# A change to a kernel

A Trainium2 kernel in Tile. Each change is traced through the code before it is run; then its result is given, and at the end why.

## The inputs

The reference program's inputs, by name, type and shape:

~~~text
x: float32 [2708, 512]
adj: float32 [2708, 2708]
L0_gnn_W: float32 [512, 512]
L0_gnn_b: float32 [512]
L2_gnn_W_sa: float32 [512, 512]
L2_gnn_a_sa: float32 [1, 1024]
L2_gnn_W_gcnb: float32 [512, 512]
L2_gnn_b_gcnb: float32 [512]
L2_gnn_Wa: float32 [1, 1024]
L2_gnn_ba: float32 [1]
L2_gnn_Wb: float32 [1, 1024]
L2_gnn_bb: float32 [1]
L3_gnn_weight: float32 [512, 512]
~~~

## The kernel

This version passes the check below. Parts that the changes do not touch are left out, as marked.

~~~python
from contextlib import ExitStack, contextmanager
import concourse.bass as bass
import concourse.tile as tile
from concourse import mybir
from concourse.masks import make_identity
from concourse._compat import with_exitstack
F32 = mybir.dt.float32
F32R = mybir.dt.float32r
BF16 = mybir.dt.bfloat16
F16 = mybir.dt.float16
I32 = mybir.dt.int32
AF = mybir.ActivationFunctionType
ALU = mybir.AluOpType
AX = mybir.AxisListType
PSUM = bass.MemoryType.PSUM
DRAM = bass.MemoryType.DRAM
P = 128
LN_EPS = 1e-5
HEAD_EPS = 1e-12
SUM_EPS = 1e-5
SLOPE = 0.01
MASKED = 1e30
# ... lines 23 to 26 left out
HALVES = ((0, 0), (3, 4), (3, 3), (2, 3), (2, 2), (2, 3), (2, 2), (2, 2), (2, 2), (2, 2), (2, 2),
          (2, 2), (2, 2), (1, 1), (1, 1), (1, 2), (1, 2), (1, 2), (1, 1), (1, 2), (1, 2), (0, 0))
HALF = 64
# ... lines 30 to 35 left out
def over_partitions(row: bass.AP, n: int):
    return bass.AP(tensor=row.tensor, offset=row.offset, ap=[[0, P], [1, n]])
# ... lines 38 to 56 left out
):
    nc = tc.nc
    N, D = x.shape
    KC = D // P
    NB = -(-N // P)
    W = 2 * P
    NG = -(-N // W)
    CH = 3
# ... lines 65 to 67 left out
    def rows(b: int) -> int:
        return min(P, N - b * P)
# ... lines 70 to 73 left out
    parts = [(j, min(CH, NFULL - j), P) for j in range(0, NFULL, CH)]
# ... lines 75 to 78 left out
    const = ctx.enter_context(tc.tile_pool(name="const", bufs=1))
    feat = ctx.enter_context(tc.tile_pool(name="feat", bufs=1))
    fa_ctx = ctx.enter_context(ExitStack())
    stream = ctx.enter_context(tc.tile_pool(name="stream", bufs=AHEAD + 1))
    work = ctx.enter_context(tc.tile_pool(name="work", bufs=2))
    small = ctx.enter_context(tc.tile_pool(name="small", bufs=4))
    ps_mm = ctx.enter_context(tc.tile_pool(name="ps_mm", bufs=6, space=PSUM))
# ... lines 86 to 90 left out
    ident = const.tile([P, P], F32, name="ident")
# ... lines 92 to 96 left out
    half = const.tile([P, NB], F32, name="half")
# ... lines 98 to 115 left out
    cols = const.tile([P, NB, 6], F32, name="cols")
# ... lines 117 to 136 left out
        ready = {}
        acc = {}
# ... lines 139 to 147 left out
                    b: [ps_mm.tile([P, D], F32, tag="mm", name=f"l{layer}_{n}_{b}") for n in products]
# ... lines 149 to 169 left out
        ps = ps_sm.tile([P, KC, P], dt, tag="sm", name=f"{name}p{b}")
# ... lines 171 to 177 left out
        ps = ps_mm.tile([P, D], F32, tag="mm", name=f"{name}{b}")
# ... lines 179 to 185 left out
            ps = ps_sm.tile([P, KC * P], F32, tag="sm", name=f"{name}{b0_}")
# ... lines 187 to 195 left out
        st = small.tile([P, 6], F32, tag="st", name=f"st_{name}")
        nc.vector.bn_stats(st[:m], t[:m])
        mv = small.tile([P, 2], F32, tag="mv", name=f"mv_{name}")
# ... lines 199 to 207 left out
    with tc.tile_pool(name="pre0", bufs=1) as pre:
# ... lines 209 to 227 left out
        nc.gpsimd.tensor_tensor(head, row_cnt, half, op=ALU.pow)
# ... lines 229 to 242 left out
    with tc.tile_pool(name="l1", bufs=1) as l1:
# ... lines 244 to 248 left out
            inc = l1.tile([P, CH, W], F32, tag="inc", name=f"inc{g}_{part}", bufs=PREP + 2)
# ... lines 250 to 264 left out
    with tc.tile_pool(name="l2", bufs=1) as l2:
        sl_row = l2.tile([P, N], F32, name="sl_row")
        with tc.tile_pool(name="pre2", bufs=1) as pre:
            wsa = pre.tile([P, KC, D], F32, name="wsa")
            weights(wsa, w_sa)
            wg = pre.tile([P, KC, D], F32, name="wg")
# ... lines 271 to 273 left out
            vrows = pre.tile([4 * KC, P], F32, name="vrows")
            nc.scalar.dma_start(vrows[: 2 * KC], wa.rearrange("o (c q) -> (o c) q", q=P))
            nc.scalar.dma_start(vrows[2 * KC :], wb.rearrange("o (c q) -> (o c) q", q=P))
            vec = pre.tile([P, 6, KC], F32, name="vec")
            pv = ps_sm.tile([P, KC * P], F32, tag="sm", name="pv")
# ... lines 279 to 292 left out
                pc = ps_sm.tile([P, KC * P], F32, tag="sm", name=f"pc{b}")
# ... lines 294 to 303 left out
        with tc.tile_pool(name="main2", bufs=2) as main:
# ... lines 305 to 342 left out
            def finish2(b, p_b, p_a):
                m = rows(b)
                g, ib = divmod(b, 2)
                pc = ps_sm.tile([P, KC * P], F32, tag="sm", name=f"ps2_{b}")
                for n, s in enumerate(sums[g]):
                    nc.tensor.matmul(
                        pc[:m, n : n + 1], s[:, ib * P : ib * P + m], ones, start=True, stop=True
                    )
                att = small.tile([P, 4], F32, tag="att", name=f"att{b}")
                nc.vector.tensor_scalar(att[:m, 2:3], pc[:m, 0:1], SUM_EPS, None, op0=ALU.add)
                nc.vector.reciprocal(att[:m, 2:3], att[:m, 2:3])
                nc.vector.tensor_tensor(
                    att[:m, 0:2], pc[:m, 1:3], cols[:m, b, 1:4:2], op=ALU.add
                )
                nc.scalar.activation(att[:m, 0:2], att[:m, 0:2], AF.Sigmoid)
                nc.vector.tensor_tensor(att[:m, 3:4], att[:m, 0:1], att[:m, 2:3], op=ALU.mult)
                t = work.tile([P, D], F32, tag="t", name=f"t2_{b}")
                nc.vector.tensor_scalar(t[:m], bg_row[:m], att[:m, 1:2], None, op0=ALU.mult)
                nc.vector.scalar_tensor_tensor(
                    t[:m], p_b[:m], att[:m, 1:2], t[:m], op0=ALU.mult, op1=ALU.add
                )
                nc.vector.scalar_tensor_tensor(
                    t[:m], p_a[:m], att[:m, 3:4], t[:m], op0=ALU.mult, op1=ALU.add
                )
                nc.scalar.activation(t[:m], t[:m], AF.Sigmoid)
                nc.vector.tensor_tensor(t[:m], t[:m], fb[b][:m], op=ALU.add)
                layernorm(fb[b], t, m, f"2_{b}")
            run_layer(2, ["b", "a"], prep2, finish2)
    fa_ctx.close()
    l3 = ctx.enter_context(tc.tile_pool(name="l3", bufs=1))
    xw = [l3.tile([P, D], F32R, tag=f"xw{b}", name=f"xw{b}") for b in range(NB)]
    with tc.tile_pool(name="pre3", bufs=1) as pre:
# ... lines 375 to 393 left out
        av = a[:r, :nj, :w]
        hi = l3.tile([P, CH, W], F32R, tag="hi", name=f"hi{g}_{part}", bufs=PREP + 2)
        lo = l3.tile([P, CH, W], F32R, tag="lo", name=f"lo{g}_{part}", bufs=PREP + 2)
# ... lines 397 to 412 left out
def sparse_layers(ctx, tc, x, adj, adj_t, w0_t, b0, w_sa, a_sa, w_gcnb, b_gcnb, wa, ba, wb, bb, w3_t,
                  out, over):
    nc = tc.nc
    N, D = x.shape
# ... lines 417 to 423 stand in the diff
        return tuple(range(NB)) if b == 0 else DIRECT.get(b, ())
    def tiles(b: int) -> int:
        return len(direct(b)) + ROOM[b]
    const = ctx.enter_context(tc.tile_pool(name="s_const", bufs=1))
# ... lines 428 to 435 stand in the diff
    ]
    index_of = {
        g[0]: const.tile([P, sum(ROOM[b] for b in g)], I32, tag=f"i{g[0]}", name=f"i{g[0]}")
        for g in GROUPS
    }
    at_of = {b: sum(ROOM[c] for c in g if c < b) for g in GROUPS for b in g}
    index = {
        b: index_of[g[0]][:, at_of[b] : at_of[b] + ROOM[b]] for g in GROUPS for b in g
# ... lines 444 to 450 stand in the diff
    ones = const.tile([P, 1], F32, name="s_ones")
    nc.vector.memset(ones, 1.0)
    sides = const.tile([P, 3], BF16, name="s_sides")
    nc.vector.memset(sides, 1.0)
    nc.vector.memset(sides[HALF:, 0:1], 0.0)
# ... lines 456 to 465 left out
    dia = const.tile([P, NB], F32, name="s_dia")
    dia_own = const.tile([P, NB], F32, name="s_dia_own")
    nc.vector.memset(dia_own, 0.0)
    dia_pos = const.tile([P, NB], F32, name="s_dia_pos")
# ... lines 470 to 484 stand in the diff
    @contextmanager
    def in_order():
        traced = nc.cur_bb.bb.instructions
        last = traced[-1]
# ... lines 489 to 503 left out
        r0, r1 = r[:m, 0, :n], r[:m, 1, :n]
# ... lines 505 to 507 left out
        for step_ in newton_steps(dst, v, r0, r1, n):
# ... lines 509 to 523 left out
        st = small.tile([P, 6], F32, tag="st", name=f"st_{name}")
        nc.vector.bn_stats(st[:m], t[:m])
        mv = small.tile([P, 2], F32, tag="mv", name=f"mv_{name}")
# ... lines 527 to 544 left out
    ps_mm = l01_ps.enter_context(tc.tile_pool(name="s_ps_mm", bufs=2, reuse_waits="tile", space=PSUM))
    l0_ps = ctx.enter_context(ExitStack())
    ps_t = l0_ps.enter_context(
        tc.tile_pool(name="s_ps_t", bufs=1, side="right", reuse_waits="tile", space=PSUM)
    )
    ps_s = l0_ps.enter_context(
        tc.tile_pool(name="s_ps_s", bufs=1, side="right", reuse_waits="tile", space=PSUM)
    )
    with tc.tile_pool(name="s_pre", bufs=1) as pre:
        TM = max(ROOM)
        TS = max(sum(ROOM[b] for b in g) for g in GROUPS)
# ... lines 556 to 582 left out
        zero = pre.tile([P, D], F32, tag="y", name="s_zero", bufs=3)[:, :P]
        nc.vector.memset(zero, 0.0)
        for d in (y_rows, x1_rows, x2_rows, xw_rows):
            z = zero.bitcast(F16)[:, :P] if d is xw_rows else zero
            nc.scalar.dma_start(
# ... lines 588 to 596 stand in the diff
            out=tri, in_=tri, pattern=[[1, P]], compare_op=ALU.is_gt, fill=0.0, base=0,
            channel_multiplier=-1,
# ... lines 599 to 613 left out
        nc.vector.tensor_scalar(off_dia, ident, 0.0, None, op0=ALU.is_equal)
# ... lines 615 to 618 left out
        order = pre.tile([P, TM], F32, name="s_order")
# ... lines 620 to 659 left out
        for mask in masks:
# ... lines 661 to 756 left out
            nc.vector.tensor_copy(base[:, 0, :n], search[g]["before"])
# ... lines 758 to 778 left out
            after = pre.tile([P, TA * P], BF16, tag="after", name=f"after{b0_}", bufs=1)
# ... lines 780 to 854 left out
        sum0 = ps_mm.tile([P, D], F32, tag="sum0", name="l0_0", bufs=1)
# ... lines 856 to 867 left out
            xt = pre.tile([P, KC, P], F32, tag="xt", name=f"xt0_{b}", bufs=2)
# ... lines 869 to 873 left out
            ps = ps_mm.tile([P, D], F32, tag="mm", name=f"y{b}")
# ... lines 875 to 1059 left out
        n_over = pre.tile([1, 1], F32, name="s_n_over")
        nc.vector.tensor_reduce(n_over, most, axis=AX.X, op=ALU.add)
        nc.vector.tensor_copy(over, n_over)
# ... lines 1063 to 1074 stand in the diff
        return f[j] if j else old0
    def span(b: int, i: int):
        t, (nu, nl) = i - len(direct(b)), HALVES[b]
        if 0 <= t < nu:
            return 0, HALF
        return (HALF if t >= ROOM[b] - nl else 0), rows(b)
    def runs_of(b: int, most: int):
        runs = []
        for i in range(tiles(b)):
            if runs and runs[-1][2] == span(b, i) and runs[-1][1] < most:
                i0, n, at = runs.pop()
                runs.append((i0, n + 1, at))
            else:
                runs.append((i, 1, span(b, i)))
        return runs
    def in_turns(b: int):
        kinds = {}
        for i in range(tiles(b)):
            kinds.setdefault(span(b, i), []).append(i)
        whole = kinds.pop((0, rows(b)))
        upper, lower = kinds.get((0, HALF), []), kinds.get((HALF, rows(b)), [])
        turns = []
        for k in range(max(len(upper), len(lower))):
            turns += upper[k : k + 1] + lower[k : k + 1]
        return whole + turns
    def add_tile(ps, b: int, i: int, weights, moving, order):
        r0, r1 = span(b, i)
# ... lines 1102 to 1106 left out
    sum1 = ps_mm.tile([P, D], F32, tag="sum1", name="l1_0", bufs=1)
    with tc.tile_pool(name="s_l0", bufs=10, reuse_waits="tile") as lp:
        a_row = lp.tile([P, 2, D], F32, tag="a_row", name="s_a_row", bufs=1)
        vec = lp.tile([P, 2, KC], F32, tag="vec", name="s_vec", bufs=1)
# ... lines 1111 to 1117 stand in the diff
                )
        def attention_columns(s: int):
# ... lines 1120 to 1136 stand in the diff
            neg = lp.tile([P, D], F32, tag="scr", name=f"s_neg{k}", bufs=1)
            nc.vector.tensor_scalar(neg, w3, 0.0, None, op0=ALU.is_lt)
# ... lines 1139 to 1143 left out
        def grow1(j: int):
            r = rows(j)
            inc = lp.tile([P, P], F32, tag="inc0", name=f"inc0_{j}", bufs=2)
# ... lines 1147 to 1150 left out
            nc.vector.tensor_tensor(inc[:r], inc[:r], a, op=ALU.add)
            nc.tensor.matmul(
                sum1, inc[:r], (f[j] if j else first[1])[:r, :D], start=(not grown1),
                stop=(len(grown1) == NB - 1),
            )
# ... lines 1156 to 1162 stand in the diff
        def several(*actions):
            def act():
# ... lines 1165 to 1177 left out
        for at, b in enumerate(sequence):
# ... lines 1179 to 1189 left out
                        src[i] = lp.tile([P, D], F32, tag="own", name=f"y_own{b}", bufs=1)
# ... lines 1191 to 1193 left out
                ps = ps_mm.tile([P, D], F32, tag="mm", name=f"l0_{b}")
# ... lines 1195 to 1206 left out
            nc.sync.dma_start(x1_rows[b * P : b * P + m, :], old[:m, :D])
            for step_ in between.get(at, []):
                step_()
        for b in sequence[-2:]:
# ... lines 1211 to 1269 stand in the diff
        t = work.tile([P, D], F32, tag="t", name=f"t1_{b}")
        nc.scalar.activation(t[:m], old[:m, :D], AF.Copy, scale=own1[:m, b : b + 1])
        nc.vector.scalar_tensor_tensor(
# ... lines 1273 to 1306 stand in the diff
                nd = len(direct(b))
                order_ = in_turns(b)
                src = {i: features(b, i, first[1]) for i in range(nd)}
                for i in order_:
                    if i >= nd:
# ... lines 1312 to 1322 stand in the diff
                    row = head_row[:, None, b * P + r0 : b * P + r1].to_broadcast(
                        [P, n, r1 - r0]
                    )
                    nc.vector.scalar_tensor_tensor(iv, a, 0.0, row, op0=ALU.is_gt, op1=ALU.mult)
                    nc.vector.tensor_tensor(iv, iv, a, op=ALU.add)
                    for i in range(n):
                        inc_of[i0 + i] = iv[:, i, :]
                for i in order_:
# ... lines 1331 to 1344 stand in the diff
    with tc.tile_pool(name="s_l2o", bufs=1, reuse_waits="tile") as op, \
            tc.tile_pool(name="s_l2", bufs=2, reuse_waits="tile") as lp, \
            tc.tile_pool(name="s_ps_pr", bufs=2, reuse_waits="tile", space=PSUM) as ps_pr, \
# ... lines 1348 to 1470 stand in the diff
            nc.vector.tensor_scalar(att[:m, 1:2], att[:m, 1:2], 1.0, None, op0=ALU.add)
            nc.vector.scalar_tensor_tensor(
                att[:m, 3:4], att[:m, 0:1], 1.0, att[:m, 2:3], op0=ALU.add, op1=ALU.mult
            )
            t = work.tile([P, D], F32, tag="t", name=f"t2_{b}")
            nc.vector.tensor_scalar(t[:m], bg_row[:m], att[:m, 1:2], None, op0=ALU.mult)
            for th, ps in ((t[:m, :H], pg[:m, :H]), (t[:m, H:], pc[:m, 1 : H + 1])):
                nc.vector.scalar_tensor_tensor(
# ... lines 1479 to 1485 stand in the diff
                t[:m], t[:m], 0.5, old[:m, :D], op0=ALU.mult, op1=ALU.add
            )
            layernorm(new[:m, :D], t, m, f"2_{b}", on_pool=True)
            bx = op.tile([P, D], BF16, tag="bx", name=f"bx{b}", bufs=2)
            nc.vector.tensor_scalar(bx[:m], new[:m, :D], 0.0, None, op0=ALU.is_gt)
            st["bx"] = bx
        def sign_product(b: int):
            m = rows(b)
            bx = state.pop(b)["bx"]
            tb = ps_s2.tile([P, KC, P], BF16, tag="sm", name=f"tb{b}")
            for k in range(KC):
# ... lines 1497 to 1503 stand in the diff
                )
            if b == 0:
                nc.scalar.copy(xw0, px)
            xw = op.tile([P, D], F16, tag="xw", name=f"xw{b}", bufs=2)
            nc.scalar.copy(xw[:m], px[:m])
            nc.scalar.dma_start(xw_rows[b * P : b * P + m, :], xw[:m])
        AHEAD2 = 2
# ... lines 1511 to 1542 stand in the diff
            tc.tile_pool(name="s_ps_w", bufs=1, reuse_waits="tile", space=PSUM) as ps_w, \
            tc.tile_pool(name="s_ps_3", bufs=3, reuse_waits="tile", space=PSUM) as ps_3:
# ... lines 1545 to 1548 left out
            p = lp.tile([P, 2, PW], F32R, tag="parts", name=f"p{name}", bufs=4)
# ... lines 1550 to 1569 left out
            st = small.tile([P, 6], F32, tag="st", name=f"st_3_{b}")
# ... lines 1571 to 1597 left out
        whole = [ps_w.tile([P, D], F32, tag=f"w{b}", name=f"l3_{b}") for b in range(WHOLE3)]
# ... lines 1599 to 1620 left out
        for at, b in enumerate(order3):
# ... lines 1622 to 1628 left out
            ps = ps_3.tile([P, D], F32, tag="mm", name=f"l3_{b}")
# ... lines 1630 to 1695 left out
):
# ... lines 1697 to 1717 left out
    for name, a in given.items():
        a = np.ascontiguousarray(a)
        arrays[f"in_{name}_dram"] = a
        args.append(
            nc.dram_tensor(
# ... lines 1723 to 1725 left out
    args.append(nc.dram_tensor("out_dram", x.shape, F32, kind="ExternalOutput").ap())
# ... lines 1727 to 1730 left out
~~~

## The check

Each version is built for the chip and then run in the instruction-level simulator with its race detector on. The run must end, and the outputs must be finite and agree with the reference within bounds. A version can fail by a data race, a semaphore race, a deadlock, NaN or inf, wrong values, a read of memory that it has not written, or a refusal by the build. The simulator fills memory that was never written with NaN and refuses most reads of bytes that still belong to an earlier tile. Tile gives a tile its slot at its first write; tiles of one tag take their slots in the order in which the code first writes them, while other ready work may be reordered; a deadlock over slots is found when the kernel is built.

## Change 1, to the kernel above

~~~diff
--- before.py
+++ after.py
@@ -417,7 +417,8 @@
     KC = D // P
     NB = -(-N // P)
     PAD = N
-    FW = D + 4
+    XW = 2 * D + 2
+    EXTRA = 4
     def rows(b: int) -> int:
         return min(P, N - b * P)
     def direct(b: int):
@@ -428,8 +429,8 @@
     feat = ctx.enter_context(tc.tile_pool(name="s_feat", bufs=1))
     small = ctx.enter_context(tc.tile_pool(name="s_small", bufs=4))
     dram = ctx.enter_context(tc.tile_pool(name="s_dram", bufs=1, space=DRAM))
-    f = [feat.tile([P, FW], F32, tag=f"f{b}", name=f"f{b}") for b in range(NB)]
-    f0_other = feat.tile([P, FW], F32, tag="f0_other", name="f0_other")
+    f = [feat.tile([P, D], F32, tag=f"f{b}", name=f"f{b}") for b in range(NB)]
+    f0_other = feat.tile([P, D], F32, tag="f0_other", name="f0_other")
     first = [f[0], f0_other]
     packed = [feat.tile([P, NB, P], F32, tag="a0", name="a0")] + [
         feat.tile([P, tiles(b), rows(b)], F32, tag=f"a{b}", name=f"a{b}") for b in range(1, NB)
@@ -444,7 +445,7 @@
     }
     y_rows = dram.tile([PAD + P, D], F32, tag="y_rows", name="y_rows")
     x1_rows = dram.tile([PAD + P, D], F32, tag="x1_rows", name="x1_rows")
-    x2_rows = dram.tile([PAD + P, FW], F32, tag="x2_rows", name="x2_rows")
+    x2_rows = dram.tile([PAD + P, XW], F32, tag="x2_rows", name="x2_rows")
     xw_rows = dram.tile([PAD + P, D], F16, tag="xw_rows", name="xw_rows")
     ident = const.tile([P, P], F32, name="s_ident")
     make_identity(nc, ident)
@@ -470,15 +471,13 @@
     own0 = const.tile([P, NB], F32, name="s_own0")
     own1 = const.tile([P, NB], F32, name="s_own1")
     head0_row = const.tile([P, P], F32, name="s_head0_row")
-    vl_row = const.tile([P, D], F32, name="s_vl_row")
-    for t in (*f, f0_other):
-        nc.vector.memset(t[:, D + 1 :], 0.0)
+    cols = const.tile([P, NB, EXTRA], F32, name="s_cols")
     def own_by_itself(b: int) -> bool:
         return b not in direct(b)
     def gathered(pool, dst_w: int, src, b: int, i: int, dtype=F32):
-        t = pool.tile([P, FW if dst_w > D else D], dtype, tag="xg", name=f"xg{b}_{i}")
+        t = pool.tile([P, dst_w], dtype, tag="xg", name=f"xg{b}_{i}")
         nc.gpsimd.indirect_dma_start(
-            out=t[:, :dst_w], out_offset=None, in_=src[:, :],
+            out=t, out_offset=None, in_=src[:, :],
             in_offset=bass.IndirectOffsetOnAxis(ap=index[b][:, i : i + 1], axis=0),
         )
         return t
@@ -588,9 +587,13 @@
                 d[PAD:, :D].rearrange("p (k i) -> p k i", i=P),
                 z[:, None, :].to_broadcast([P, KC, P]),
             )
-        masked = pre.tile([P, FW - D], F32, name="s_masked")
+        nc.scalar.dma_start(
+            x2_rows[PAD:, D : 2 * D].rearrange("p (k i) -> p k i", i=P),
+            zero[:, None, :].to_broadcast([P, KC, P]),
+        )
+        masked = pre.tile([P, XW - 2 * D], F32, name="s_masked")
         nc.vector.memset(masked, MASKED)
-        nc.scalar.dma_start(x2_rows[PAD:, D:], masked)
+        nc.scalar.dma_start(x2_rows[PAD:, 2 * D :], masked)
         tri = pre.tile([P, P], F32, name="s_tri")
         nc.vector.memset(tri, 1.0)
         nc.gpsimd.affine_select(
@@ -1063,12 +1066,11 @@
     l01 = ctx.enter_context(ExitStack())
     heads = l01.enter_context(tc.tile_pool(name="s_heads", bufs=1, reuse_waits="tile"))
     head_row = heads.tile([P, N], F32, name="s_head_row")
+    wsa = heads.tile([P, KC, D + EXTRA], F32, name="s_wsa")
     work = ctx.enter_context(tc.tile_pool(name="s_work", bufs=2, side="right", reuse_waits="tile"))
     w2 = ctx.enter_context(ExitStack())
     wp = w2.enter_context(tc.tile_pool(name="s_w2", bufs=1, side="right", reuse_waits="tile"))
-    wsa = wp.tile([P, KC, D], F32, name="s_wsa")
     bw = wp.tile([P, KC, D], BF16, name="s_bw")
-    vr_row = wp.tile([P, D], F32, name="s_vr_row")
     sequence = [0, 1, NB - 1, *range(2, NB - 1)]
     def features(b: int, i: int, old0):
         j = direct(b)[i]
@@ -1111,7 +1113,7 @@
         b0_row = lp.tile([P, D], F32, tag="b0_row", name="s_b0_row", bufs=1)
         nc.scalar.dma_start(b0_row, over_partitions(b0, D))
         def attention_loads():
-            nc.scalar.dma_start(wsa, w_sa.rearrange("(k p) o -> p k o", p=P))
+            nc.scalar.dma_start(wsa[:, :, :D], w_sa.rearrange("(k p) o -> p k o", p=P))
             for s in range(2):
                 nc.scalar.dma_start(
                     a_row[:, s, :], over_partitions(a_sa[0, s * D : (s + 1) * D], D)
@@ -1120,17 +1122,12 @@
             for k in range(KC):
                 scr = lp.tile([P, D], F32, tag="scr", name=f"scr{s}_{k}", bufs=1)
                 nc.vector.scalar_tensor_tensor(
-                    scr, wsa[:, k, :], 1.0, a_row[:, s, :], op0=ALU.mult, op1=ALU.mult,
+                    scr, wsa[:, k, :D], 1.0, a_row[:, s, :], op0=ALU.mult, op1=ALU.mult,
                     accum_out=vec[:, s, k : k + 1],
                 )
-        def attention_rows():
-            for s, row in enumerate((vl_row, vr_row)):
-                pv = ps_t.tile([P, KC, P], F32, tag="t", name=f"pv{s}")
-                for k in range(KC):
-                    nc.tensor.transpose(
-                        pv[:, k, :], vec[:, s, k : k + 1].to_broadcast([P, P]), ident
-                    )
-                nc.scalar.copy(row.rearrange("p (k i) -> p k i", i=P), pv)
+        def attention_sides():
+            for c, side in enumerate((1, 0)):
+                nc.vector.tensor_copy(wsa[:, :, D + c], vec[:, side, :])
         def signs(k: int):
             w3 = work.tile([P, D], F32, tag="xb", name=f"s_w3_{k}")
             nc.scalar.dma_start(w3, w3_t[k * P : (k + 1) * P, :])
@@ -1156,7 +1153,7 @@
             grown1.append(j)
         between = {
             2: [attention_loads], 4: [lambda: attention_columns(0)],
-            5: [lambda: attention_columns(1)], 6: [attention_rows],
+            5: [lambda: attention_columns(1)], 6: [attention_sides],
             8: [lambda: signs(0)], 10: [lambda: signs(1)], 12: [lambda: signs(2)],
             14: [lambda: signs(3)],
         }
@@ -1211,59 +1208,53 @@
             grow1(b)
     l0_ps.close()
     wp2 = w2.enter_context(tc.tile_pool(name="s_w22", bufs=1, side="right", reuse_waits="tile"))
-    vrows = wp2.tile([2 * KC, P], F32, name="s_vrows")
-    nc.scalar.dma_start(vrows[:KC], wa[0, :D].rearrange("(c q) -> c q", q=P))
-    nc.scalar.dma_start(vrows[KC:], wb[0, :D].rearrange("(c q) -> c q", q=P))
+    vrows = wp2.tile([2 * KC, 2, P], F32, name="s_vrows")
+    for c, lo in enumerate((D, 0)):
+        nc.scalar.dma_start(
+            vrows[:KC, c, :], wa[0, lo : lo + D].rearrange("(c q) -> c q", q=P)
+        )
+        nc.scalar.dma_start(
+            vrows[KC:, c, :], wb[0, lo : lo + D].rearrange("(c q) -> c q", q=P)
+        )
     bab = wp2.tile([P, 2], F32, name="s_bab")
     nc.scalar.dma_start(bab[:, 0:1], over_partitions(ba, 1))
     nc.scalar.dma_start(bab[:, 1:2], over_partitions(bb, 1))
-    own_row = wp2.tile([P, 2, D], F32, name="s_own_row")
-    nc.scalar.dma_start(own_row[:, 0, :], over_partitions(wa[0, D:], D))
-    nc.scalar.dma_start(own_row[:, 1, :], over_partitions(wb[0, D:], D))
     bg_row = wp2.tile([P, D], F32, name="s_bg_row")
     nc.scalar.dma_start(bg_row, over_partitions(b_gcnb, D))
-    wg = wp2.tile([P, KC, D + 2], F32, name="s_wg")
-    nc.scalar.dma_start(wg[:, :, :D], w_gcnb.rearrange("(k p) o -> p k o", p=P))
+    kept = [wp2.tile([P, D + EXTRA], F32, name=f"s_h{b}") for b in range(2)]
     l2_ps = ctx.enter_context(ExitStack())
     ps_acc = l2_ps.enter_context(
-        tc.tile_pool(name="s_ps_acc", bufs=2, side="right", reuse_waits="tile", space=PSUM)
+        tc.tile_pool(name="s_ps_acc", bufs=1, side="right", reuse_waits="tile", space=PSUM)
     )
     state = {}
     def old_new(b: int):
         return (f[b], f[b]) if b else (first[0], first[1])
     def open_block(b: int, pool, ps_pool, tag: str):
         m = rows(b)
-        old, _ = old_new(b)
         own = small.tile([P, 5], F32, tag="own", name=f"own{b}")
-        for c, row in enumerate((vl_row, own_row[:, 0, :], own_row[:, 1, :])):
-            scr = work.tile([P, D], F32, tag="xb", name=f"scr2_{b}_{c}")
-            nc.vector.scalar_tensor_tensor(
-                scr[:m], old[:m, :D], 1.0, row[:m], op0=ALU.mult, op1=ALU.mult,
-                accum_out=own[:m, c : c + 1],
-            )
-        nc.vector.tensor_tensor(own[:m, 1:3], own[:m, 1:3], bab[:m], op=ALU.add)
+        nc.vector.tensor_tensor(own[:m, 1:3], cols[:m, b, 2:4], bab[:m], op=ALU.add)
         slp = ps_pool.tile([P, KC * P], F32, tag=tag, name=f"slp{b}")
-        nc.tensor.transpose(slp[:, :m], own[:m, 0:1].to_broadcast([m, P]), ident[:m, :m])
+        nc.tensor.transpose(slp[:, :m], cols[:m, b, 1:2].to_broadcast([m, P]), ident[:m, :m])
         sl = pool.tile([P, P], F32, tag="sl", name=f"sl{b}")
         nc.vector.tensor_copy(sl[:, :m], slp[:, :m])
         esum = pool.tile([P, P], F32, tag="esum", name=f"esum{b}")
         state[b] = {"own": own, "sl": sl, "esum": esum, "src": {}, "ae": {}, "parts": []}
-    def weights_of(ev, av, sl, a, scores, name: str):
-        n = len(scores)
-        for i, score in enumerate(scores):
-            nc.scalar.activation(ev[:, i, :], sl, AF.Identity, bias=score)
-        nc.vector.scalar_tensor_tensor(ev, ev, SLOPE, ev, op0=ALU.mult, op1=ALU.max)
-        nc.vector.tensor_scalar(av, a, 0.0, MASKED, op0=ALU.is_equal, op1=ALU.mult)
-        nc.vector.tensor_tensor(ev, ev, av, op=ALU.add)
-        nc.scalar.activation(ev, ev, AF.Exp, scale=-1.0)
-    def add_products(b: int, src, ae, r: int, is_first: bool, is_last: bool, at):
-        acc = state[b]["acc"]
-        for k in range(KC):
-            nc.tensor.matmul(
-                acc[:, k, :].rearrange("p (h i) -> p h i", h=2)[:, :, at[0] : at[1]],
-                src[:r, k * P : (k + 1) * P], ae[:r],
-                start=(is_first and k % 2 == 0), stop=(is_last and k % 2 == 1),
-            )
+    banks = [0]
+    def open_sums(b: int):
+        k = banks[0] % 2
+        banks[0] += 1
+        state[b]["sums"] = [
+            ps_acc.tile([P, D], F32, tag=f"{c}{k}", name=f"{c}{b}") for c in ("e", "a")
+        ]
+    def weights_of(e, mask, parts):
+        for ev, _, sl, _, scores in parts:
+            for i, score in enumerate(scores):
+                nc.scalar.activation(ev[:, i, :], sl, AF.Identity, bias=score)
+        nc.vector.scalar_tensor_tensor(e, e, SLOPE, e, op0=ALU.mult, op1=ALU.max)
+        for _, mv, _, a, _ in parts:
+            nc.vector.tensor_scalar(mv, a, 0.0, MASKED, op0=ALU.is_equal, op1=ALU.mult)
+        nc.vector.tensor_tensor(e, e, mask, op=ALU.add)
+        nc.scalar.activation(e, e, AF.Exp, scale=-1.0)
     def finish1(b: int, ps):
         m = rows(b)
         old, new = (f[b], f[b]) if b else (first[1], first[0])
@@ -1273,34 +1264,66 @@
             t[:m], ps[:m], rdeg[:m, b : b + 1], t[:m], op0=ALU.mult, op1=ALU.add
         )
         layernorm(new[:m, :D], t, m, f"1_{b}", on_act=True)
-        nc.vector.scalar_tensor_tensor(
-            t[:m], new[:m, :D], 1.0, vr_row[:m], op0=ALU.mult, op1=ALU.mult,
-            accum_out=new[:m, D : D + 1],
-        )
-        nc.sync.dma_start(x2_rows[b * P : b * P + m, :], new[:m, :])
+        nc.sync.dma_start(x2_rows[b * P : b * P + m, :D], new[:m])
     with tc.tile_pool(name="s_l1", bufs=8, reuse_waits="tile") as lp:
-        pv = ps_mm.tile([P, D], F32, tag="mm", name="pv2")
-        nc.tensor.transpose(pv[:, : 2 * KC], vrows, ident[: 2 * KC, : 2 * KC])
-        nc.vector.tensor_copy(
-            wg[:, :, D:].rearrange("p k t -> p t k"),
-            pv[:, : 2 * KC].rearrange("p (t k) -> p t k", t=2),
-        )
-        def grow2(j: int, n: int):
-            r = rows(j)
-            st = state[0]
-            ae = lp.tile([P, 2, P], F32, tag="ae0", name=f"ae0_{j}", bufs=2)
-            av, ev = ae[:r, 0, :], ae[:r, 1, :]
-            a = packed[0][:r, j, :]
+        def gate_columns(dst, c: int, pool, tag: str):
+            pv = pool.tile([P, D], F32, tag=tag, name=f"pv2_{c}")
+            nc.tensor.transpose(pv[:, : 2 * KC], vrows[:, c, :], ident[: 2 * KC, : 2 * KC])
+            nc.vector.tensor_copy(
+                dst.rearrange("p k t -> p t k"),
+                pv[:, : 2 * KC].rearrange("p (t k) -> p t k", t=2),
+            )
+        gate_columns(wsa[:, :, D + 2 :], 0, ps_mm, "mm")
+        H = D // 2
+        hs = {}
+        def project1(j: int):
+            m = rows(j)
+            pt = ps_mm.tile([P, KC, P], F32, tag="sum0", name=f"xt1p_{j}", bufs=1)
+            for k in range(KC):
+                nc.tensor.transpose(pt[:, k, :m], f[j][:m, k * P : (k + 1) * P], ident[:m, :m])
+            xt = lp.tile([P, KC, P], F32, tag="xt1", name=f"xt1_{j}", bufs=2)
+            nc.scalar.copy(xt[:, :, :m], pt[:, :, :m])
+            p0 = ps_acc.tile([P, D], F32, tag="a1", name=f"h0_{j}")
+            p1 = ps_acc.tile([P, D], F32, tag="e1", name=f"h1_{j}")
+            for ps, w in ((p0[:m, :H], wsa[:, :, :H]), (p1[:m, : H + EXTRA], wsa[:, :, H:])):
+                for k in range(KC):
+                    nc.tensor.matmul(
+                        ps, xt[:, k, :m], w[:, k, :], start=(k == 0), stop=(k == KC - 1)
+                    )
+            h = kept[j] if j < 2 else lp.tile(
+                [P, D + EXTRA], F32, tag="h", name=f"h_{j}", bufs=4
+            )
+            nc.scalar.copy(h[:m, :H], p0[:m, :H])
+            nc.vector.tensor_copy(h[:m, H:], p1[:m, : H + EXTRA])
+            nc.sync.dma_start(x2_rows[j * P : j * P + m, D : 2 * D + 1], h[:m, : D + 1])
+            nc.vector.tensor_copy(cols[:m, j, :], h[:m, D:])
+            hs[j] = h
+        grown2 = []
+        def grow2(js):
+            r, n, st = rows(js[0]), len(js), state[0]
+            e = lp.tile([P, G2, P], F32, tag="e0", name=f"e0_{js[0]}", bufs=2)[:r, :n, :]
+            mask = lp.tile([P, G2, P], F32, tag="mask0", name=f"m0_{js[0]}", bufs=1)[:r, :n, :]
+            a = packed[0][:r, js[0] : js[0] + n, :]
             weights_of(
-                ev[:, None, :], av[:, None, :], st["sl"][:r], a[:, None, :],
-                [f[j][:r, D : D + 1]], f"0_{j}",
-            )
-            nc.scalar.copy(av, a)
-            if n:
-                nc.vector.tensor_tensor(st["esum"][:r], st["esum"][:r], ev, op=ALU.add)
-            else:
-                nc.vector.tensor_copy(st["esum"], ev)
-            add_products(0, f[j], ae, r, n == 0, n == NB - 1, (0, P))
+                e, mask, [(e, mask, st["sl"][:r], a, [cols[:r, j, 0:1] for j in js])]
+            )
+            for i in range(n):
+                if grown2 or i:
+                    nc.vector.tensor_tensor(
+                        st["esum"][:r], st["esum"][:r], e[:, i, :], op=ALU.add
+                    )
+                else:
+                    nc.vector.tensor_copy(st["esum"], e[:, i, :])
+            for i, j in enumerate(js):
+                at = dict(start=(not grown2), stop=(len(grown2) == NB - 1))
+                se, sa = st["sums"]
+                nc.tensor.matmul(se, e[:, i, :], hs.pop(j)[:r, :D], **at)
+                nc.tensor.matmul(sa, a[:, i, :], f[j][:r], **at)
+                grown2.append(j)
+        G2 = 2
+        left = [(0, 1), (NB - 1,)] + [
+            tuple(range(j, min(j + G2, NB - 1))) for j in range(2, NB - 1, G2)
+        ]
         for at, b in enumerate(sequence):
             m = rows(b)
             if b:
@@ -1312,11 +1335,11 @@
                         src[i] = gathered(lp, D, x1_rows, b, i - nd)
                 ps = ps_mm.tile([P, D], F32, tag="mm", name=f"l1_{b}")
                 inc_of = {}
-                for i0, n, (r0, r1) in runs_of(b, 4):
+                for i0, n, (r0, r1) in runs_of(b, 3):
                     a = packed[b][:, i0 : i0 + n, r0:r1]
                     half = r1 - r0 == HALF
                     inc = lp.tile(
-                        [P, 4, HALF if half else P], F32, tag=f"inc{int(half)}",
+                        [P, 3, HALF if half else P], F32, tag=f"inc{int(half)}",
                         name=f"inc{b}_{i0}", bufs=4 if half else 3,
                     )
                     iv = inc[:, :n, : r1 - r0]
@@ -1331,14 +1354,17 @@
                     add_tile(ps, b, i, inc_of[i], src[i][:, :D], order_)
             else:
                 ps = sum1
-            if at > 2:
-                grow2(sequence[at - 3], at - 3)
+            if left and left[0][-1] in sequence[: max(at - 2, 0)]:
+                grow2(left.pop(0))
             finish1(b, ps)
+            if at:
+                project1(sequence[at - 1])
             if at == 1:
                 open_block(0, wp2, ps_mm, "mm")
-                state[0]["acc"] = ps_acc.tile([P, KC, 2 * P], F32, tag="acc", name="acc0")
-        for n in range(NB - 3, NB):
-            grow2(sequence[n], n)
+                open_sums(0)
+        project1(sequence[-1])
+        for js in left:
+            grow2(js)
     l01.close()
     l01_ps.close()
     xw0 = feat.tile([P, D], F32R, tag="xw0", name="xw0")
@@ -1348,123 +1374,181 @@
             tc.tile_pool(name="s_ps_s2", bufs=2, reuse_waits="tile", space=PSUM) as ps_s2:
         ident_b = op.tile([P, P], BF16, name="s_ident_b")
         nc.vector.tensor_copy(ident_b, ident)
+        wg = op.tile([P, KC, D + 2], F32, name="s_wg")
+        nc.scalar.dma_start(wg[:, :, :D], w_gcnb.rearrange("(k p) o -> p k o", p=P))
+        gate_columns(wg[:, :, D:], 1, ps_s2, "sm")
         CH = 3
+        PAIRS = 2
         def parts_of_sums(b: int):
-            return ([None] if own_by_itself(b) else []) + runs_of(b, CH)
+            runs = runs_of(b, CH)
+            whole = [[r] for r in runs if r[2] == (0, rows(b))]
+            nd, (nu, nl) = len(direct(b)), HALVES[b]
+            halves = []
+            for k in range(0, max(nu, nl), PAIRS):
+                halves.append([
+                    (i0 + k, min(PAIRS, n - k), at)
+                    for i0, n, at in (
+                        (nd, nu, (0, HALF)), (tiles(b) - nl, nl, (HALF, rows(b)))
+                    )
+                    if n > k
+                ])
+            return whole + halves
+        def prepare_own(b: int):
+            m, own = rows(b), state[b]["own"]
+            if not own_by_itself(b):
+                return
+            nc.vector.tensor_tensor(
+                own[:m, 3:4], cols[:m, b, 1:2], cols[:m, b, 0:1], op=ALU.add
+            )
+            nc.vector.scalar_tensor_tensor(
+                own[:m, 3:4], own[:m, 3:4], SLOPE, own[:m, 3:4], op0=ALU.mult, op1=ALU.max
+            )
+            nc.scalar.activation(own[:m, 3:4], own[:m, 3:4], AF.Exp, scale=-1.0)
+            nc.vector.scalar_tensor_tensor(
+                own[:m, 4:5], dia_own[:m, b : b + 1], 0.0, own[:m, 3:4],
+                op0=ALU.not_equal, op1=ALU.mult,
+            )
+            h = lp.tile([P, D], F32, tag="h_own", name=f"h_own{b}", bufs=1)
+            nc.sync.dma_start(h[:m], x2_rows[b * P : b * P + m, D : 2 * D])
+            state[b]["h"] = h
         def prepare(b: int, c: int):
-            m = rows(b)
             st = state[b]
-            sl, esum = st["sl"], st["esum"]
-            run = st["parts"][c]
-            if run is None:
-                own = st["own"]
-                ae = lp.tile([P, 2, P], F32, tag="aeo", name=f"aeo{b}", bufs=2)
-                nc.vector.tensor_tensor(
-                    own[:m, 3:4], own[:m, 0:1], f[b][:m, D : D + 1], op=ALU.add
-                )
-                nc.vector.scalar_tensor_tensor(
-                    own[:m, 3:4], own[:m, 3:4], SLOPE, own[:m, 3:4], op0=ALU.mult, op1=ALU.max
-                )
-                nc.scalar.activation(own[:m, 3:4], own[:m, 3:4], AF.Exp, scale=-1.0)
-                nc.vector.scalar_tensor_tensor(
-                    own[:m, 4:5], dia_own[:m, b : b + 1], 0.0, own[:m, 3:4],
-                    op0=ALU.not_equal, op1=ALU.mult,
-                )
-                nc.scalar.activation(
-                    ae[:m, 0, :m], ident[:m, :m], AF.Copy, scale=dia_own[:m, b : b + 1]
-                )
-                if m < P:
-                    nc.vector.memset(esum, 0.0)
-                nc.scalar.activation(esum[:m, :m], ident[:m, :m], AF.Copy, scale=own[:m, 4:5])
-                nc.scalar.copy(ae[:m, 1, :m], esum[:m, :m])
-                st["ae"][c] = ae
-                return
-            i0, n, (r0, r1) = run
+            sl, esum, part = st["sl"], st["esum"], st["parts"][c]
             nd = len(direct(b))
-            for i in range(i0, i0 + n):
-                if i < nd:
-                    st["src"][i] = features(b, i, first[0])
+            width = sum(n * (r1 - r0) for _, n, (r0, r1) in part)
+            e_all = lp.tile([P, CH * P], F32, tag="ae", name=f"ae{b}_{c}", bufs=3)[:, :width]
+            mask = lp.tile([P, CH * P], F32, tag="mask", name=f"mask{b}_{c}", bufs=1)[:, :width]
+            views, at = [], 0
+            for i0, n, (r0, r1) in part:
+                scores = []
+                for i in range(i0, i0 + n):
+                    if i < nd:
+                        j = direct(b)[i]
+                        st["src"][i] = (f[j], kept[j])
+                        scores.append(cols[:, j, 0:1])
+                    else:
+                        g = gathered_2(b, i - nd)
+                        st["src"][i] = (g[:, :D], g[:, D : 2 * D])
+                        scores.append(g[:, 2 * D : 2 * D + 1])
+                w = r1 - r0
+                views.append((
+                    e_all[:, at : at + n * w].rearrange("p (t i) -> p t i", t=n),
+                    mask[:, at : at + n * w].rearrange("p (t i) -> p t i", t=n),
+                    sl[:, r0:r1], packed[b][:, i0 : i0 + n, r0:r1], scores,
+                ))
+                at += n * w
+            weights_of(e_all, mask, views)
+            for (i0, n, (r0, r1)), (ev, *_) in zip(part, views):
+                for i in range(n):
+                    st["ae"][i0 + i] = ev[:, i, :]
+                if c == 0:
+                    nc.vector.tensor_reduce(
+                        esum[:, r0:r1, None], ev.rearrange("p t i -> p i t"), axis=AX.X,
+                        op=ALU.add,
+                    )
+                elif n == 1:
+                    nc.vector.tensor_tensor(
+                        esum[:, r0:r1], esum[:, r0:r1], ev[:, 0, :], op=ALU.add
+                    )
                 else:
-                    st["src"][i] = gathered_2(b, i - nd)
-            a = packed[b][:, i0 : i0 + n, r0:r1]
-            ae = lp.tile([P, CH * 2 * P], F32, tag="ae", name=f"ae{b}_{i0}", bufs=3)
-            ae = ae[:, : n * 2 * (r1 - r0)].rearrange("p (t h i) -> p t h i", t=n, h=2)
-            av, ev = ae[:, :, 0, :], ae[:, :, 1, :]
-            weights_of(
-                ev, av, sl[:, r0:r1], a, [st["src"][i][:, D : D + 1] for i in range(i0, i0 + n)],
-                f"{b}_{i0}",
-            )
-            nc.vector.tensor_copy(av, a)
-            if c == 0:
-                nc.vector.tensor_reduce(
-                    esum[:, :m, None], ev.rearrange("p t i -> p i t"), axis=AX.X, op=ALU.add
-                )
-            elif n == 1:
-                nc.vector.tensor_tensor(
-                    esum[:, r0:r1], esum[:, r0:r1], ev[:, 0, :], op=ALU.add
-                )
-            else:
-                part = lp.tile([P, P], F32, tag="part", name=f"part{b}_{i0}")
-                nc.vector.tensor_reduce(
-                    part[:, r0:r1, None], ev.rearrange("p t i -> p i t"), axis=AX.X, op=ALU.add
-                )
-                nc.vector.tensor_tensor(
-                    esum[:, r0:r1], esum[:, r0:r1], part[:, r0:r1], op=ALU.add
-                )
-            st["ae"][c] = ae
+                    some = lp.tile([P, P], F32, tag="part", name=f"part{b}_{i0}")
+                    nc.vector.tensor_reduce(
+                        some[:, r0:r1, None], ev.rearrange("p t i -> p i t"), axis=AX.X,
+                        op=ALU.add,
+                    )
+                    nc.vector.tensor_tensor(
+                        esum[:, r0:r1], esum[:, r0:r1], some[:, r0:r1], op=ALU.add
+                    )
         def gathered_2(b: int, t: int):
-            g = lp.tile([P, FW], F32, tag="xg", name=f"xg2_{b}_{t}", bufs=7)
+            g = lp.tile([P, XW], F32, tag="xg", name=f"xg2_{b}_{t}", bufs=7)
             nc.gpsimd.indirect_dma_start(
                 out=g, out_offset=None, in_=x2_rows[:, :],
                 in_offset=bass.IndirectOffsetOnAxis(ap=index[b][:, t : t + 1], axis=0),
             )
             return g
         def accumulate(b: int, c: int):
-            m = rows(b)
             st = state[b]
             if c == 0:
-                st["acc"] = ps_acc.tile([P, KC, 2 * P], F32, tag="acc", name=f"acc{b}")
-            ae, run = st["ae"].pop(c), st["parts"][c]
-            last = c == len(st["parts"]) - 1
-            if run is None:
-                add_products(b, f[b], ae[:, :, :m], m, True, last, (0, m))
-                return
-            i0, n, at = run
-            for i in range(n):
-                add_products(
-                    b, st["src"][i0 + i], ae[:, i], P, c == 0 and i == 0, last and i == n - 1, at
-                )
-        H = D // 2
+                open_sums(b)
+            order = in_turns(b)
+            part = st["parts"][c]
+            mine = {i for i0, n, _ in part for i in range(i0, i0 + n)}
+            todo = [i for i in order if i in mine]
+            def products(i: int, which: str):
+                xv, hv = st["src"][i]
+                r0, r1 = span(b, i)
+                ps, weights, moving = (
+                    (st["sums"][0], st["ae"][i], hv[:, :D]) if which == "e"
+                    else (st["sums"][1], packed[b][:, i, r0:r1], xv)
+                )
+                nc.tensor.matmul(
+                    ps[r0:r1], weights, moving, start=(i == order[0]),
+                    stop=all(span(b, k) != (r0, r1) for k in order[order.index(i) + 1 :])
+                    and (r1 - r0 == HALF or all(span(b, k) == (r0, r1) for k in order)),
+                )
+            while todo:
+                i = todo.pop(0)
+                products(i, "e")
+                if todo and span(b, i)[1] == HALF and span(b, todo[0])[0] == HALF:
+                    k = todo.pop(0)
+                    products(k, "a")
+                    products(i, "a")
+                    products(k, "e")
+                else:
+                    products(i, "a")
+        def take_sums(b: int):
+            m, st = rows(b), state[b]
+            x_ = old_new(b)[0]
+            t = lp.tile([P, D], F32, tag="sum_a", name=f"sum_a{b}", bufs=1)
+            if own_by_itself(b):
+                nc.vector.scalar_tensor_tensor(
+                    t[:m], x_[:m], dia_own[:m, b : b + 1], st["sums"][1][:m],
+                    op0=ALU.mult, op1=ALU.add,
+                )
+            else:
+                nc.scalar.copy(t[:m], st["sums"][1][:m])
+            st["a"] = t
+        def transpose2(b: int):
+            m, st = rows(b), state[b]
+            tp = ps_s2.tile([P, KC, P], F32, tag="sm", name=f"tp{b}")
+            for k in range(KC):
+                nc.tensor.transpose(
+                    tp[:, k, :m], st["a"][:m, k * P : (k + 1) * P], ident[:m, :m]
+                )
+            pt = op.tile([P, KC, P], F32, tag="pt", name=f"pt2_{b}", bufs=1)
+            nc.scalar.copy(pt[:, :, :m], tp[:, :, :m])
+            st["pt"] = pt
         def project2(b: int):
             m = rows(b)
             st = state[b]
-            acc = st["acc"]
-            pt = op.tile([P, KC, 2, P], F32, tag="pt", name=f"pt2_{b}", bufs=1)
-            for k in range(0, KC, 2):
-                nc.scalar.copy(
-                    pt[:, k : k + 2, :, :m],
-                    acc[:, k : k + 2, :].rearrange("p k (h i) -> p k h i", h=2)[:, :, :, :m],
-                )
-            pc = ps_s2.tile([P, KC * P], F32, tag="sm", name=f"pc{b}")
+            pt = st["pt"]
+            pc = ps_pr.tile([P, D], F32, tag="pr", name=f"pc{b}")
+            pg = ps_pr.tile([P, D], F32, tag="pr", name=f"pg{b}")
             nc.tensor.matmul(pc[:m, 0:1], st["esum"][:, :m], ones, start=True, stop=True)
-            ph = ps_pr.tile([P, D], F32, tag="pr", name=f"ph{b}")
-            pg = ps_pr.tile([P, D], F32, tag="pr", name=f"pg{b}")
-            for h, ps, w in (
-                (0, pg[:m, :H], wg[:, :, :H]), (0, pc[:m, 1 : H + 3], wg[:, :, H:]),
-                (1, ph[:m], wsa),
-            ):
+            for ps, w in ((pg[:m, :H], wg[:, :, :H]), (pc[:m, 1 : H + 3], wg[:, :, H:])):
                 for k in range(KC):
                     nc.tensor.matmul(
-                        ps, pt[:, k, h, :m], w[:, k, :], start=(k == 0), stop=(k == KC - 1)
-                    )
-            st.update(pc=pc, ph=ph, pg=pg)
+                        ps, pt[:, k, :m], w[:, k, :], start=(k == 0), stop=(k == KC - 1)
+                    )
+            st.update(pc=pc, pg=pg)
         def finish2(b: int):
             m = rows(b)
             st = state[b]
-            own, pc, ph, pg = st["own"], st["pc"], st["ph"], st["pg"]
+            own, pc, pg = st["own"], st["pc"], st["pg"]
             old, new = old_new(b)
             att = small.tile([P, 4], F32, tag="att", name=f"att{b}")
-            nc.vector.tensor_scalar(att[:m, 2:3], pc[:m, 0:1], SUM_EPS, None, op0=ALU.add)
+            part = st["sums"][0]
+            if own_by_itself(b):
+                u = work.tile([P, D], F32, tag="xb", name=f"u{b}")
+                nc.vector.scalar_tensor_tensor(
+                    u[:m], st["h"][:m], own[:m, 4:5], part[:m], op0=ALU.mult, op1=ALU.add
+                )
+                part = u
+                nc.vector.scalar_tensor_tensor(
+                    att[:m, 2:3], pc[:m, 0:1], SUM_EPS, own[:m, 4:5], op0=ALU.add, op1=ALU.add
+                )
+            else:
+                nc.vector.tensor_scalar(att[:m, 2:3], pc[:m, 0:1], SUM_EPS, None, op0=ALU.add)
             nc.vector.reciprocal(att[:m, 2:3], att[:m, 2:3])
             nc.vector.tensor_tensor(att[:m, 0:2], pc[:m, H + 1 : H + 3], own[:m, 1:3], op=ALU.add)
             nc.scalar.activation(att[:m, 0:2], att[:m, 0:2], AF.Tanh, scale=0.5)
@@ -1479,7 +1563,7 @@
                     th, ps, att[:m, 1:2], th, op0=ALU.mult, op1=ALU.add
                 )
             nc.vector.scalar_tensor_tensor(
-                t[:m], ph[:m], att[:m, 3:4], t[:m], op0=ALU.mult, op1=ALU.add
+                t[:m], part[:m], att[:m, 3:4], t[:m], op0=ALU.mult, op1=ALU.add
             )
             nc.scalar.activation(t[:m], t[:m], AF.Tanh, scale=0.25)
             nc.vector.scalar_tensor_tensor(
@@ -1497,7 +1581,7 @@
                 nc.tensor.transpose(tb[:, k, :m], bx[:m, k * P : (k + 1) * P], ident_b[:m, :m])
             xt = op.tile([P, KC, P], BF16, tag="xt3", name=f"xt3_{b}", bufs=2)
             nc.scalar.copy(xt[:, :, :m], tb[:, :, :m])
-            px = ps_pr.tile([P, D], F32, tag="pr", name=f"px{b}")
+            px = ps_s2.tile([P, D], F32, tag="sm", name=f"px{b}")
             for k in range(KC):
                 nc.tensor.matmul(
                     px[:m], xt[:, k, :m], bw[:, k, :], start=(k == 0), stop=(k == KC - 1)
@@ -1511,32 +1595,40 @@
         def open_and_list(b: int):
             open_block(b, lp, ps_s2, "sm")
             state[b]["parts"] = parts_of_sums(b)
+            prepare_own(b)
         order2 = sequence[1:]
         open_and_list(order2[0])
-        ready = 0
+        take_sums(0)
+        ready, two_back, back = 0, None, 0
+        def finish_back(b: int):
+            project2(b)
+            finish2(b)
         for at, b in enumerate(order2):
             nxt = order2[at + 1] if at + 1 < len(order2) else None
             if nxt:
                 open_and_list(nxt)
+            behind = [lambda b=back: transpose2(b), lambda b=back: finish_back(b)]
+            if two_back is not None:
+                behind.append(lambda b=two_back: sign_product(b))
             for c in range(len(state[b]["parts"])):
                 if c >= ready:
                     prepare(b, c)
                 accumulate(b, c)
+                if behind:
+                    behind.pop(0)()
             ready = 0
             if nxt:
                 ready = min(AHEAD2, len(state[nxt]["parts"]))
                 for c in range(ready):
                     prepare(nxt, c)
-            if at == 0:
-                project2(0)
-                finish2(0)
-            else:
-                sign_product(order2[at - 1])
-            project2(b)
-            finish2(b)
-            if at == 0:
-                sign_product(0)
-        sign_product(order2[-1])
+            for step_ in behind:
+                step_()
+            take_sums(b)
+            two_back, back = back, b
+        transpose2(back)
+        finish_back(back)
+        sign_product(two_back)
+        sign_product(back)
     l2_ps.close()
     w2.close()
     with tc.tile_pool(name="s_l3", bufs=11, reuse_waits="tile") as lp, \
~~~

### Trace

1. Hunks in order.
- Constants: `FW = D + 4` becomes `XW = 2 * D + 2`, `EXTRA = 4`.
- `f` and `f0_other` narrow to `[P, D]`, and the memset of `t[:, D + 1 :]` goes. DRAM `x2_rows` widens to XW.
- `cols` [P, NB, 4] is added, `vl_row` and `vr_row` go, and `gathered` writes the whole tile.
- The pad rows of `x2_rows` get zeros in D:2D and MASKED in 2D onwards.
- `wsa` moves to `heads` with D+4 columns, and `attention_sides` fills D and D+1.
- `vrows` becomes [2KC, 2, P], `kept` is added, `own_row` goes and `wg` moves to layer 2.
- `ps_acc` takes tags e0, a0, e1, a1 with one buffer each.
- Layer 1 gains `project1` and a paired `grow2`; runs drop from 4 to 3.
- Layer 2 gets new parts, `prepare_own`, two sums per block, `take_sums`, `transpose2`, a narrower `project2`, and a later `sign_product`.

2. Sizes. `signs(0)` to `signs(3)` give KC = 4 and D = 512, so XW = 1026. `HALVES` has 22 entries, so NB = 22, and `sequence` is 0, 1, 21, 2, ..., 20.

3. PSUM. In layer 1 `ps_mm` holds mm twice, sum0 and sum1, which is 4 banks. `ps_acc` holds four tiles of 512 fp32, 4 banks, so the total is 8. In layer 2 it is 4 + 2 (`ps_pr`) + 2 (`ps_s2`) = 8. The Trainium skill gives 8 banks of 2 KiB, and each new matmul output (512, 256, 260 and 258 columns) stays in one bank.

4. Do the column meanings agree? `enumerate((1, 0))` puts the right vector in column D and the left one in D+1. `gate_columns(wsa[:, :, D + 2 :], 0, ...)` takes `lo = D`, the own halves of wa and wb. `project1` copies `h[:m, D:]` to `cols`, so 0 is the neighbour score, 1 feeds `slp`, and `cols[:m, b, 2:4]` gets `bab`. All four are written before `open_block(0)`, which follows `project1(0)` at at = 1.

5. Could `grow2` take an `h` that is absent or evicted? At at = 4, `sequence[:2]` is [0, 1], so (0, 1) grows; both were projected at at = 1 and 2. At at = 5, (21,) grows, projected at at = 3. Pair (2, 3) waits until at = 7, when `sequence[:5]` holds 3; h2, h3 and h4 are then live, three of four buffers. The last regular pair is (16, 17) at at = 21; after `project1(20)` h18, h19 and h20 are live. `start=(not grown2)` is true once, and `stop` is true at the 22nd append. This closes.

6. Do `project1` and block 0's sums collide? `open_sums(0)` has k = 0 and takes e0 and a0, while `project1` uses a1 and e1. Block 1 then takes e1 and a1. Block 21 takes e0 and a0 at at = 1, after `take_sums(0)` and `finish_back(0)`; the loop `for step_ in behind` empties the list first. No bank is wanted by a tile whose readers come later.

7. `kept` has two entries and `prepare` indexes `kept[j]` for j in `direct(b)`. `DIRECT` is left out, so its contents are not judged. `kept` also passes `name=f"s_h{b}"` with no tag. A shared tag would stall the second tile, but the names differ, and no printed line says how such a pair is keyed.

8. Half-block accumulation. For block 1, `(3, 4)` gives parts with 2+2, then 1+2 tiles, after the whole runs. `in_turns` lists whole tiles first, so `order[0]` is in part 0 and is the only start in each bank. The halves write `ps[0:64]` and `ps[64:128]` without start, onto columns whose bits are set. By the PSUM page of the Trainium skill that accumulates. Part 0 is a whole run, so its `tensor_reduce` initialises `esum` over all m columns.

9. Slots in layer 2. `h_own` has one buffer, yet block 2's load is traced before `finish2(21)` reads block 21's. `finish2(21)` needs block 21's sums and own tile, none of which depends on block 2's load. Other ready work may pass the waiting DMA, so there is no cycle. Whole 3 plus halves 4 is at most 7 gathers ahead, against `bufs=7`. `ae` needs two ahead against three, and two `bx` are live before `sign_product` releases one. This holds.

10. Own terms. `take_sums` adds `x_ * dia_own` to the adjacency sum, the denominator adds `own[:m, 4:5]`, and `u` adds `h * own4`. These stand for the removed `aeo` products. Each VectorE instruction there has one PSUM tensor input, as the skill's PSUM page requires.

11. Space. Layer 1 gains about 10.75 KiB in `s_l1` and 4.5 in `kept` and `vrows`; it loses 8 (`wg`), 4 (`own_row`) and 4 (the two rows). Layer 2 gains about 14 KiB of `xg` against `wsa`, the rows and smaller `ae` and `pt`. The total cannot be formed from the printed lines, and the growth is near zero.

12. Who writes every byte that a gather of `x2_rows` reads? For real rows `finish1` writes `x2_rows[b * P : b * P + m, :D]`, which is 0 to 511. `project1` writes `D : 2 * D + 1` from `h[:m, : D + 1]`, which is 512 to 1024. Column 1025 gets nothing. The `masked` store covers 1024 and 1025 only in rows from PAD.

13. Is column 1025 read? `gathered_2` allocates `[P, XW]` and issues `out=g, ... in_=x2_rows[:, :]`, so each gathered row moves all 1026 words. Every index below N therefore fetches one word that was never written. The old version stored the full `new[:m, :]` after memsetting `t[:, D + 1 :]`, so its pad columns had a writer; that memset is gone.

14. Does the word reach arithmetic? The uses are `g[:, :D]`, `g[:, D : 2 * D]` and `g[:, 2 * D : 2 * D + 1]`, so 1025 is dropped after the DMA and the outputs would not carry its NaN. The remaining question is whether the transfer itself counts. The check lists a read of unwritten memory as a failure, and the gather is such a read.

15. Weighing. Arithmetic, banks and slots close on the printed lines. The fault that stands is the gather of the unwritten last column of `x2_rows`, met on every schedule at the first layer-2 gather of a real row. The forecast is a read of memory never written. The main doubt is that the simulator may only notice NaN when an engine consumes it, in which case this version would pass.

Verdict before the run: it reads memory that it has not written, or goes out of bounds (chance of passing: 42 in 100).

### Result

The version produced NaN or inf.

~~~text
NonfiniteError: x2_rows_126 has 128 nan elements, 0.09746588693957114% of the runs that the gather moves
~~~

## Trying a fix

Steps 12 and 13 found it: column 1025 of `x2_rows` has no writer in real rows. The message's 128 NaN are one for each of 128 rows of 1026 words, 1/1026 or 0.0975%. `project1` must store the computed word `h[:, D + 1]` too.

~~~diff
--- before.py
+++ after.py
@@ -1296,5 +1296,5 @@
             nc.scalar.copy(h[:m, :H], p0[:m, :H])
             nc.vector.tensor_copy(h[:m, H:], p1[:m, : H + EXTRA])
-            nc.sync.dma_start(x2_rows[j * P : j * P + m, D : 2 * D + 1], h[:m, : D + 1])
+            nc.sync.dma_start(x2_rows[j * P : j * P + m, D:XW], h[:m, : D + 2])
             nc.vector.tensor_copy(cols[:m, j, :], h[:m, D:])
             hs[j] = h
~~~

With D = 512 the store now fills columns 512 to 1025 from 514 columns of `h`, all written by `project1` just before, and `finish1` fills 0 to 511, so each gathered word has a writer. No tile grows and no slot changes. The failed run stopped at a gather, so the half-block sums and the delayed finishes of layer 2 may still hide a second fault; their arithmetic agrees on the printed lines. Chance of passing: 84 in 100.

The patched version passed the check.

The run confirms the cause: with `D:XW` stored from `h[:m, : D + 2]`, the check passes, and no second fault showed; the patched version was not run on a chip. The patch cures the fault: word 1025 of real rows now has a writer. It adds no wait or instruction and gives up no part of the change. The price is one more stored word per row.

## Why change 1 failed

The rule comes from the message: the words that a gather moves are tested for finiteness, whether or not a later instruction uses them. Before the change the old kernel zeroed `t[:, D + 1 :]` and stored `new[:m, :]` whole, so its padding words had a writer.

On a chip the stale word would be moved and ignored, since no slice of `g` takes it. Only the checker objects (not run on a chip).

The trace in hindsight. The verdict's first half was right: steps 12 and 13 decided it, and the patched version passes with that store alone widened. Step 14's question, whether the transfer itself counts, is settled: it does, and the test speaks of non-finite words. Step 15's doubt that NaN is noticed only "when an engine consumes it" is settled against. The verdict's "or goes out of bounds" did not occur.

False: step 11, "about 10.75 KiB"; the tiles sum to 8256 + 4096 + 2048 + 1024 - 2048 - 1536 - 1024 = 10,816 bytes, 10.6 KiB. Nothing rests on it.

Step 7 left `DIRECT` and the tag question open; the patched version, which keeps `kept` and `direct`, settles both for this check. Step 2 takes NB from the length of `HALVES`, an inference.

To carry over. When a row in DRAM is widened and is filled by several partial stores, add up their column ranges against the width that the gather moves; a padding word that the gather moves still needs a writer under this check, even if nothing later uses it.
